# A change to a kernel

A Trainium2 kernel in Tile for eight cores. Each change is traced through the code before it is run; then its result is given, and at the end why.

## The inputs

From the reference program:

~~~python
kernel_name = 'mk_flamingo_gated_d2_seqx_r8_d5ba0e'
~~~

The reference program's inputs, by name, type and shape, before any split over the cores:

~~~text
x: bfloat16 [32, 64, 512]
ctx_4096: bfloat16 [32, 64, 512]
g_xattn: bfloat16 [2]
g_ffn: bfloat16 [2]
L0_xattn_Wq: bfloat16 [64, 64]
L0_xattn_bq: bfloat16 [64]
L0_xattn_Wk: bfloat16 [64, 64]
L0_xattn_bk: bfloat16 [64]
L0_xattn_Wv: bfloat16 [64, 64]
L0_xattn_bv: bfloat16 [64]
L0_xattn_Wo: bfloat16 [64, 64]
L0_xattn_bo: bfloat16 [64]
L0_ffn_route_w: bfloat16 [8, 512]
L0_ffn_A: bfloat16 [8, 16, 512]
L0_ffn_Bw: bfloat16 [8, 512, 16]
L1_xattn_Wq: bfloat16 [1536, 512]
L1_xattn_Wk: bfloat16 [384, 512]
L1_xattn_Wv: bfloat16 [384, 512]
L1_xattn_Wo: bfloat16 [512, 1536]
L1_ffn_router_w: bfloat16 [512, 16]
L1_ffn_router_b: bfloat16 [16]
L1_ffn_router_bias: bfloat16 [16]
L1_ffn_ew1: bfloat16 [16, 512, 128]
L1_ffn_eb1: bfloat16 [16, 128]
L1_ffn_ew2: bfloat16 [16, 512, 128]
L1_ffn_eb2: bfloat16 [16, 128]
L1_ffn_ew3: bfloat16 [16, 128, 512]
L1_ffn_eb3: bfloat16 [16, 512]
L1_ffn_sw1: bfloat16 [512, 256]
L1_ffn_sb1: bfloat16 [256]
L1_ffn_sw2: bfloat16 [512, 256]
L1_ffn_sb2: bfloat16 [256]
L1_ffn_sw3: bfloat16 [256, 512]
L1_ffn_sb3: bfloat16 [512]
~~~

## The kernel

This version passes the check below.

~~~python
import concourse.bass as bass
import concourse.tile as tile
from concourse import mybir
F = mybir.dt.float32
B = mybir.dt.bfloat16
A = mybir.AluOpType
ACT = mybir.ActivationFunctionType
X = mybir.AxisListType.X
BIG = -1.0e30
NS = 8
def input_shard_spec():
    r = ("core_a", "core_b", "hbm")
    return {"x": (r, None, None), "ctx_4096": (r, None, None)}
def windows(t, p0, p1, start, nblk, blk, width):
    v = t[p0:p1, start:start + width]
    ap = v.ap
    return bass.AP(v.tensor, v.offset, [ap[0], (blk, nblk), (1, width)])
def kernel(tc, ins, outs):
    nc = tc.nc
    V, S, G, T, SP = nc.vector, nc.scalar, nc.gpsimd, nc.tensor, nc.sync
    out = outs[0]
    from contextlib import ExitStack
    with ExitStack() as es:
        cp = es.enter_context(tc.sbuf_pool(name="const", bufs=1))
        wk = es.enter_context(tc.sbuf_pool(name="work", bufs=2))
        ps = es.enter_context(tc.psum_pool(name="ps", bufs=1))
        cur = [0]
        def bank():
            return ps.tile([128, 512], F, name="bank", tag=f"a{cur[0]}", bufs=4)
        def tbank():
            return ps.tile([128, 8, 128], B, name="tbank", tag=f"a{cur[0]}", bufs=4)
        share = {"qT": "kbd", "oT": "qbd", "pexp": "vm", "vT": "kpm", "pT": "kpm", "gb": "md", "x2": "xg", "rd": "ee0", "x3": "ee0", "x3T": "xT0", "vS": "ee1", "on": "ee2"}
        def wt(shape, dt, name, bufs=1):
            return wk.tile(shape, dt, name=name, tag=f"{share.get(name, name)}_{cur[0]}", bufs=bufs)
        with tc.block(schedule_with_timeline_sim=True):
            xb = cp.tile([128, 2, 512], B, name="xb")
            cb = cp.tile([128, 2, 512], B, name="cb")
            x_v = ins["x"].rearrange("(g b) c d -> (b c) g d", b=2)
            c_v = ins["ctx_4096"].rearrange("(g b) c d -> (b c) g d", b=2)
            w0 = cp.tile([64, 4, 64], B, name="w0")
            b0 = cp.tile([4, 64], B, name="b0")
            gts = cp.tile([128, 4], B, name="gts")
            SP.dma_start(out=xb[:], in_=x_v)
            S.dma_start(out=cb[:], in_=c_v)
            SP.dma_start(out=w0[:, 1, :], in_=ins["L0_xattn_Wk"][:, :])
            S.dma_start(out=w0[:, 0, :], in_=ins["L0_xattn_Wq"][:, :])
            SP.dma_start(out=b0[1:2, :], in_=ins["L0_xattn_bk"][:].unsqueeze(0))
            S.dma_start(out=b0[0:1, :], in_=ins["L0_xattn_bq"][:].unsqueeze(0))
            SP.dma_start(out=b0[2:3, :], in_=ins["L0_xattn_bv"][:].unsqueeze(0))
            S.preload_act_table_set("natural_log_exp_and_others")
            SP.dma_start(out=w0[:, 2, :], in_=ins["L0_xattn_Wv"][:, :])
            SP.dma_start(out=w0[:, 3, :], in_=ins["L0_xattn_Wo"][:, :])
            SP.dma_start(out=b0[3:4, :], in_=ins["L0_xattn_bo"][:].unsqueeze(0))
            SP.dma_start(out=gts[:, 0:2], in_=ins["g_xattn"][:].partition_broadcast(128))
            SP.dma_start(out=gts[:, 2:4], in_=ins["g_ffn"][:].partition_broadcast(128))
            rw0 = cp.tile([8, 512], B, name="rw0")
            SP.dma_start(out=rw0[:], in_=ins["L0_ffn_route_w"][:, :])
            bwn = cp.tile([128, 4, 8, 16], B, name="bwn")
            bwl = cp.tile([128, 8, 64], B, name="bwl")
            SP.dma_start(out=bwl[:], in_=ins["L0_ffn_Bw"].rearrange("e (p k) r -> p e (k r)", k=4))
            at = cp.tile([128, 4, 128], B, name="at")
            SP.dma_start_transpose(out=at[:], in_=ins["L0_ffn_A"].rearrange("e r d -> (e r) d"))
            ctxT = cp.tile([128, 4, 256], B, name="ctxT")
            SP.dma_start_transpose(out=ctxT[:], in_=ins["ctx_4096"].rearrange("b c d -> (b c) d"))
            rbias = cp.tile([128, 16], B, name="rbias")
            SP.dma_start(out=rbias[:], in_=ins["L1_ffn_router_bias"][:].partition_broadcast(128))
            rbc = cp.tile([16, 1], B, name="rbc")
            SP.dma_start(out=rbc[:], in_=ins["L1_ffn_router_bias"][:].unsqueeze(1))
            wkT = cp.tile([128, 4, 384], B, name="wkT")
            SP.dma_start_transpose(out=wkT[:], in_=ins["L1_xattn_Wk"][:, :])
            wvT = cp.tile([128, 4, 384], B, name="wvT")
            SP.dma_start_transpose(out=wvT[:], in_=ins["L1_xattn_Wv"][:, :])
            wqT = cp.tile([128, 4, 1536], B, name="wqT", tag="wqT")
            SP.dma_start_transpose(out=wqT[:], in_=ins["L1_xattn_Wq"][:, :])
            woT = cp.tile([96, 16, 512], B, name="woT", tag="woT")
            for h in range(16):
                SP.dma_start_transpose(out=woT[:, h, :], in_=ins["L1_xattn_Wo"][:, 96 * h:96 * h + 96])
            rw1 = cp.tile([128, 4, 16], B, name="rw1")
            SP.dma_start(out=rw1[:], in_=ins["L1_ffn_router_w"].rearrange("(p k) e -> p k e", k=4))
            rb = cp.tile([128, 16], B, name="rb")
            SP.dma_start(out=rb[:], in_=ins["L1_ffn_router_b"][:].partition_broadcast(128))
            ebn = cp.tile([18, 2, 128], B, name="ebn")
            for i in (0, 1):
                SP.dma_start(out=ebn[0:16, i, :], in_=ins[f"L1_ffn_eb{i+1}"][:, :])
                SP.dma_start(out=ebn[16:18, i, :], in_=ins[f"L1_ffn_sb{i+1}"][:].rearrange("(a b) -> a b", b=128))
            eb3 = cp.tile([17, 512], B, name="eb3")
            SP.dma_start(out=eb3[0:16, :], in_=ins["L1_ffn_eb3"][:, :])
            SP.dma_start(out=eb3[16:17, :], in_=ins["L1_ffn_sb3"][:].unsqueeze(0))
            sw = [cp.tile([128, 4, 256], B, name=f"sw{i}") for i in (1, 2)]
            for i in (0, 1):
                SP.dma_start(out=sw[i][:], in_=ins[f"L1_ffn_sw{i+1}"].rearrange("(p k) i -> p k i", k=4))
            sw3 = cp.tile([128, 2, 512], B, name="sw3")
            SP.dma_start(out=sw3[:], in_=ins["L1_ffn_sw3"].rearrange("(c p) d -> p c d", p=128))
            ew12 = [cp.tile([128, NS, 4, 128], B, name=f"ew{i+1}") for i in (0, 1)]
            ew3 = cp.tile([128, NS, 512], B, name="ew3")
            def load_expert(e, t1, t2, t3):
                for i, t in ((0, t1), (1, t2)):
                    SP.dma_start(out=t, in_=ins[f"L1_ffn_ew{i+1}"][bass.ds(e, 1)].rearrange("e (p k) i -> p (e k) i", k=4))
                SP.dma_start(out=t3, in_=ins["L1_ffn_ew3"][bass.ds(e, 1)].rearrange("e i d -> i (e d)"))
            ident = cp.tile([128, 128], B, name="ident")
            G.memset(ident[:], 1.0)
            G.affine_select(out=ident[:], in_=ident[:], pattern=[[-1, 128]], compare_op=A.is_equal, fill=0.0, base=0, channel_multiplier=1)
            m32 = cp.tile([32, 47], B, name="m32")
            G.memset(m32[:], 0.0)
            G.affine_select(out=m32[:], in_=m32[:], pattern=[[1, 47]], compare_op=A.is_ge, fill=BIG, base=0, channel_multiplier=-1)
            G.affine_select(out=m32[:], in_=m32[:], pattern=[[-1, 47]], compare_op=A.is_ge, fill=BIG, base=15, channel_multiplier=1)
            zer = cp.tile([128, 128], B, name="zer")
            G.memset(zer[:], 0.0)
            hblk = cp.tile([128, 4, 32], B, name="hblk")
            dblk = cp.tile([128, 4, 8], B, name="dblk")
            G.memset(hblk[:], 0.0)
            G.memset(dblk[:], 0.0)
            mask = cp.tile([128, 47], B, name="mask")
            negi = cp.tile([128, 32], B, name="negi")
            for j in range(4):
                r = slice(32 * j, 32 * j + 32)
                G.memset(hblk[r, j, :], 1.0)
                G.memset(dblk[r, j, :], 1.0)
            hmask = cp.tile([128, 4], F, name="hmask")
            gmask = cp.tile([128, 4], F, name="gmask")
            epsT = cp.tile([128, 1], F, name="epsT")
            def consts():
                V.memset(epsT[:], 1e-5)
                V.tensor_reduce(out=hmask[:], in_=ident[:].rearrange("p (q h d) -> p h q d", q=4, d=8), op=A.add, axis=mybir.AxisListType.XY)
                V.tensor_reduce(out=gmask[:], in_=ident[:].rearrange("p (g r) -> p g r", g=4), op=A.add, axis=X)
                for j in range(4):
                    r = slice(32 * j, 32 * j + 32)
                    V.tensor_copy(out=mask[r, :], in_=m32[:])
                    V.tensor_scalar(out=negi[r, :], in0=ident[r, r], scalar1=-1.0, scalar2=None, op0=A.mult)
            tg = cp.tile([128, 4], F, name="tg")
            w0T = cp.tile([128, 4, 128], B, name="w0T")
            G.memset(w0T[:], 0.0)
            bia = cp.tile([128, 4], F, name="bia")
            bkm = cp.tile([128, 4], F, name="bkm")
            def w0_prep():
                pw, pw2 = bank(), bank()
                for i in (1, 0):
                    for h in range(2):
                        T.matmul(pw[64 * h:64 * h + 64, 64 * i:64 * i + 64], lhsT=w0[:, i, :], rhs=ident[0:64, 0:64], start=True, stop=True, tile_position=(0, 64 * h))
                for h in range(2):
                    r = slice(64 * h, 64 * h + 64)
                    V.tensor_copy(out=w0T[r, 0:2, r], in_=pw[r, 0:128].rearrange("p (a b) -> p a b", a=2))
                for h in range(2):
                    T.matmul(pw2[64 * h:64 * h + 64, 256:260], lhsT=b0[:], rhs=ident[0:4, 0:4], start=True, stop=True, tile_position=(0, 64 * h))
                for i in (2, 3):
                    for h in range(2):
                        T.matmul(pw2[64 * h:64 * h + 64, 64 * i:64 * i + 64], lhsT=w0[:, i, :], rhs=ident[0:64, 0:64], start=True, stop=True, tile_position=(0, 64 * h))
                V.tensor_copy(out=bia[:], in_=pw2[:, 256:260])
                V.tensor_scalar(out=bkm[:], in0=gmask[:], scalar1=bia[:, 1:2], scalar2=None, op0=A.mult)
                for h in range(2):
                    r = slice(64 * h, 64 * h + 64)
                    V.tensor_copy(out=w0T[r, 2:4, r], in_=pw2[r, 128:256].rearrange("p (a b) -> p a b", a=2))
            ebT = cp.tile([128, 2, 18], F, name="ebT")
            hid = cp.tile([128, 4, 4, 128], B, name="hid")
            kT = cp.tile([96, 4, 4, 128], B, name="kT")
            SC = 8.0 ** -0.5
            RS = 96.0 ** -0.5
            mrep = mask[:].unsqueeze(1)
            mine = [cp.tile([128, 512], B, name=f"mine{P}") for P in range(2)]
            tbo = cp.tile([128, 1], F, name="tbo")
            rT = cp.tile([128, 4, 8], B, name="rT")
            bwT = cp.tile([128, 4, 128], B, name="bwT")
            def gate_prep():
                eg = cp.tile([128, 4], F, name="eg")
                V.tensor_scalar(out=eg[:], in0=gts[:], scalar1=20.0, scalar2=-20.0, op0=A.min, op1=A.max)
                S.activation(out=eg[:], in_=eg[:], func=ACT.Exp, scale=2.0)
                V.tensor_scalar(out=eg[:], in0=eg[:], scalar1=1.0, scalar2=None, op0=A.add)
                V.reciprocal(out=eg[:], in_=eg[:])
                V.tensor_scalar(out=tg[:], in0=eg[:], scalar1=-2.0, scalar2=1.0, op0=A.mult, op1=A.add)
                V.tensor_tensor(out=tbo[:], in0=bia[:, 3:4], in1=tg[:, 0:1], op=A.mult)
            def ffn_prep():
                pr = tbank()
                V.tensor_copy(out=bwn[:], in_=bwl[:].rearrange("p e (k r) -> p k e r", k=4))
                for k in range(4):
                    T.transpose(pr[:, 4 + (k // 2), 64 * (k % 2):64 * (k % 2) + 8], rw0[:, 128 * k:128 * k + 128], ident[0:8, 0:8])
                    T.transpose(pr[:, k, :], bwn[:, k, :, :].rearrange("p e r -> p (e r)"), ident[:])
                V.tensor_copy(out=bwT[:].rearrange("p a b -> p (a b)").rearrange("p (o k) -> p k o", k=4), in_=pr[:, 0:4, :])
                for k in range(4):
                    V.tensor_copy(out=rT[:, k, :], in_=pr[:, 4 + (k // 2), 64 * (k % 2):64 * (k % 2) + 8])
            def warm(rhs, n):
                b = bank()
                for _ in range(n):
                    T.matmul(b[:, 0:rhs.free_size()], lhsT=ident[:], rhs=rhs, start=True, stop=True)
            def layernorm(src):
                st = wt([128, 6], F, "st", 2)
                mv = wt([128, 2], F, "mv", 2)
                rs = wt([128, 1], F, "rs", 2)
                xn = wt([128, 512], B, "xn")
                V.bn_stats(out=st[:], in_=src)
                V.bn_aggr(out=mv[:], in_=st[:])
                S.activation(out=rs[:], in_=mv[:, 1:2], func=ACT.Ln, bias=epsT[:])
                S.activation(out=rs[:], in_=rs[:], func=ACT.Exp, scale=-0.5)
                V.tensor_scalar(out=xn[:], in0=src, scalar1=mv[:, 0:1], scalar2=rs[:], op0=A.subtract, op1=A.mult)
                return xn
            def layernorm_v(src):
                st = wt([128, 6], F, "st", 2)
                mv = wt([128, 2], F, "mv", 2)
                hv = wt([128, 1], F, "hv")
                y = wt([128, 2], F, "ny")
                xn = wt([128, 512], B, "xn")
                I = mybir.dt.int32
                V.bn_stats(out=st[:], in_=src)
                V.bn_aggr(out=mv[:], in_=st[:])
                V.tensor_scalar(out=hv[:], in0=mv[:, 1:2], scalar1=1e-5, scalar2=None, op0=A.add)
                V.tensor_scalar(out=y[:, 0:1].bitcast(I), in0=hv[:].bitcast(I), scalar1=1, scalar2=None, op0=A.logical_shift_right)
                V.tensor_scalar(out=y[:, 0:1].bitcast(I), in0=y[:, 0:1].bitcast(I), scalar1=-1, scalar2=0x5F3759DF, op0=A.mult, op1=A.add)
                V.tensor_scalar(out=hv[:], in0=hv[:], scalar1=-0.5, scalar2=None, op0=A.mult)
                for _ in range(3):
                    V.tensor_tensor(out=y[:, 1:2], in0=y[:, 0:1], in1=y[:, 0:1], op=A.mult)
                    V.tensor_tensor(out=y[:, 1:2], in0=y[:, 1:2], in1=hv[:], op=A.mult)
                    V.scalar_tensor_tensor(out=y[:, 0:1], in0=y[:, 1:2], scalar=1.5, in1=y[:, 0:1], op0=A.add, op1=A.mult)
                V.tensor_scalar(out=xn[:], in0=src, scalar1=mv[:, 0:1], scalar2=y[:, 0:1], op0=A.subtract, op1=A.mult)
                return xn
            def l0_attn(P):
                xn0 = xn0s[P]
                x1 = wt([128, 512], F, "x1")
                kp = wt([128, 576], B, "kp")
                vp = wt([128, 576], B, "vp")
                qp = wt([128, 560], B, "qp")
                md = wt([128, 4, 560], B, "md")
                kpm = wt([128, 4, 576], B, "kpm")
                qpm = wt([128, 4, 560], B, "qpm")
                for t in (kp, vp):
                    G.memset(t[:, 0:8], 0.0)
                    G.memset(t[:, 520:576], 0.0)
                G.memset(qp[:, 0:15], 0.0)
                G.memset(qp[:, 527:560], 0.0)
                G.memset(kpm[:, :, 0:8], 0.0)
                G.memset(kpm[:, :, 520:576], 0.0)
                G.memset(md[:, :, 0:15], 0.0)
                G.memset(md[:, :, 527:560], 0.0)
                pk, pv, pq = bank(), bank(), bank()
                T.matmul(pk[:], lhsT=w0T[:, 1, :], rhs=cb[:, P, :], start=True, stop=True)
                for g in range(4):
                    S.activation(out=kpm[:, g, 8:520], in_=pk[:], func=ACT.Identity, bias=bkm[:, g:g + 1], scale=gmask[:, g:g + 1])
                    if g == 1:
                        S.activation(out=kp[:, 8:520], in_=pk[:], func=ACT.Identity, bias=bia[:, 1:2])
                T.matmul(pq[:], lhsT=w0T[:, 0, :], rhs=xn0[:], start=True, stop=True)
                V.tensor_scalar(out=qp[:, 15:527], in0=pq[:], scalar1=bia[:, 0:1], scalar2=SC, op0=A.add, op1=A.mult)
                T.matmul(pv[:], lhsT=w0T[:, 2, :], rhs=cb[:, P, :], start=True, stop=True)
                kbd = wt([128, 18, 4, 32], B, "kbd")
                vm = wt([128, 18, 4, 32], B, "vm")
                qbd = wt([128, 16, 4, 32], B, "qbd")
                for h in range(4):
                    V.tensor_scalar(out=qbd[:, :, h, :], in0=qp[:, 15:527].rearrange("p (a b) -> p a b", b=32), scalar1=hmask[:, h:h + 1], scalar2=None, op0=A.mult)
                S.activation(out=vp[:, 8:520], in_=pv[:], func=ACT.Identity, bias=bia[:, 2:3])
                mx = wt([128, 4, 16], B, "mx")
                def s_stage(g):
                    for u in range(2):
                        sp = bank()
                        T.matmul(sp[:, 0:376], lhsT=ident[:], rhs=mrep.to_broadcast([128, 8, 47]), start=True, stop=False, skip_group_check=True)
                        for i in range(8):
                            ii = 8 * u + i
                            T.matmul(sp[:, 47 * i:47 * i + 47], lhsT=qbd[:, ii, :, :].rearrange("p a b -> p (a b)"),
                                     rhs=kpm[:, g, 32 * ii:32 * ii + 47], start=False, stop=(i == 7), skip_group_check=True)
                        us = slice(8 * u, 8 * u + 8)
                        V.tensor_reduce(out=mx[:, g, us], in_=sp[:, 0:376].rearrange("p (i s) -> p i s", s=47), op=A.max, axis=X)
                        G.tensor_tensor(out=md[:, g, 15 + 256 * u:271 + 256 * u].rearrange("p (a b) -> p a b", b=32), in0=mx[:, g, us].unsqueeze(2).to_broadcast([128, 8, 32]),
                                        in1=negi[:].unsqueeze(1).to_broadcast([128, 8, 32]), op=A.mult)
                def expand_k():
                    for h in range(4):
                        V.tensor_scalar(out=kbd[:, :, h, :], in0=kp[:].rearrange("p (a b) -> p a b", b=32), scalar1=hmask[:, h:h + 1], scalar2=None, op0=A.mult)
                def expand_q(g):
                    V.tensor_scalar(out=qpm[:, g, :], in0=qp[:], scalar1=gmask[:, g:g + 1], scalar2=None, op0=A.mult)
                def expand_v():
                    for h in range(4):
                        V.tensor_scalar(out=vm[:, :, h, :], in0=vp[:].rearrange("p (a b) -> p a b", b=32), scalar1=hmask[:, h:h + 1], scalar2=None, op0=A.mult)
                def t_stage(g):
                    ee = wt([128, 17, 47], B, f"ee{g}")
                    for j0, n in ((0, 8), (8, 9)):
                        st = bank()
                        T.matmul(st[:, 0:47 * n], lhsT=ident[:], rhs=mrep.to_broadcast([128, n, 47]), start=True, stop=False, skip_group_check=True)
                        for i in range(n):
                            j = j0 + i
                            T.matmul(st[:, 47 * i:47 * i + 47], lhsT=kbd[:, j, :, :].rearrange("p a b -> p (a b)"),
                                     rhs=qpm[:, g, 32 * j:32 * j + 47], start=False, stop=False, skip_group_check=True)
                        T.matmul(st[:, 0:47 * n], lhsT=hblk[:].rearrange("p a b -> p (a b)"), rhs=windows(md[:, g, :], 0, 128, 32 * j0, n, 32, 47), start=False, stop=True, skip_group_check=True)
                        S.activation(out=ee[:, j0:j0 + n, :].rearrange("p a b -> p (a b)"), in_=st[:, 0:47 * n], func=ACT.Exp)
                    return ee
                def v_stage(g, ee):
                    r = slice(32 * g, 32 * g + 32)
                    for j in range(17):
                        lo, hi = max(0, 32 * j - 15), min(512, 32 * j + 32)
                        o = 32 * j - 15
                        T.matmul(num[r, lo:hi], lhsT=vT[:, j, r], rhs=ee[:, j, lo - o:hi - o], start=False, stop=(j == 16), skip_group_check=True, tile_position=(0, 32 * g))
                    db = dblk[:].rearrange("p a b -> p (a b)")
                    T.matmul(den[r, :], lhsT=db, rhs=ee[:, 0:16, 15:47], start=True, stop=False, skip_group_check=True, tile_position=(0, 32 * g))
                    T.matmul(den[r, :].rearrange("p (a b) -> p a b", b=32)[:, :, 17:32], lhsT=db, rhs=ee[:, 1:17, 0:15], start=False, stop=True, skip_group_check=True, tile_position=(0, 32 * g))
                yield
                s_stage(0)
                yield
                expand_k()
                expand_q(0)
                s_stage(1)
                yield
                es_ = [t_stage(0)]
                yield
                expand_q(1)
                s_stage(2)
                yield
                es_.append(t_stage(1))
                yield
                expand_q(2)
                s_stage(3)
                yield
                es_.append(t_stage(2))
                yield
                expand_q(3)
                expand_v()
                vT = wt([128, 17, 128], B, "vT")
                for j0, n in ((0, 8), (8, 8), (16, 1)):
                    pt = tbank()
                    for j in range(n):
                        T.transpose(pt[:, j, :], vm[:, j0 + j, :, :].rearrange("p a b -> p (a b)"), ident[:])
                    S.copy(out=vT[:, j0:j0 + n, :], in_=pt[:, 0:n, :])
                yield
                es_.append(t_stage(3))
                xg = wt([128, 512], F, "xg")
                G.tensor_scalar(out=xg[:], in0=xb[:, P, :], scalar1=tbo[:], scalar2=None, op0=A.add)
                yield
                num, den = bank(), bank()
                T.matmul(num[:], lhsT=zer[:], rhs=cb[:, 0, :], start=True, stop=False, skip_group_check=True)
                for g in range(4):
                    v_stage(g, es_[g])
                    yield
                rd = wt([128, 512], F, "rd")
                S.activation(out=rd[:], in_=den[:], func=ACT.Ln)
                S.activation(out=rd[:], in_=rd[:], func=ACT.Exp, scale=-1.0)
                on = wt([128, 512], B, "on")
                V.tensor_tensor(out=on[:], in0=num[:], in1=rd[:], op=A.mult)
                po = bank()
                T.matmul(po[:], lhsT=w0T[:, 3, :], rhs=on[:], start=True, stop=True)
                V.scalar_tensor_tensor(out=x1[:], in0=po[:], scalar=tg[:, 0:1], in1=xg[:], op0=A.mult, op1=A.add)
                return x1
            def l0_ffn(P, x1):
                x2 = wt([128, 512], F, "x2")
                xn1 = layernorm(x1[:])
                pt = tbank()
                for k in range(4):
                    T.transpose(pt[:, k, :], xn1[:, 128 * k:128 * k + 128], ident[:])
                yield
                xT = wt([128, 4, 128], B, "xT0")
                V.tensor_copy(out=xT[:], in_=pt[:, 0:4, :])
                ph = bank()
                for k in range(4):
                    T.matmul(ph[:, 128:136], lhsT=xT[:, k, :], rhs=rT[:, k, :], start=(k == 0), stop=(k == 3))
                ph2 = bank()
                for k in range(4):
                    T.matmul(ph2[:, 0:128], lhsT=xT[:, k, :], rhs=at[:, k, :], start=(k == 0), stop=(k == 3))
                lg = wt([128, 8], F, "lg")
                V.tensor_copy(out=lg[:], in_=ph[:, 128:136])
                m1 = wt([128, 1], F, "m1")
                V.tensor_reduce(out=m1[:], in_=lg[:], op=A.max, axis=X)
                rw = wt([128, 8], F, "rw")
                V.scalar_tensor_tensor(out=rw[:], in0=lg[:], scalar=m1[:], in1=lg[:], op0=A.is_equal, op1=A.mult)
                wh = wt([128, 8, 16], B, "wh")
                V.tensor_tensor(out=wh[:], in0=ph2[:, 0:128].rearrange("p (e r) -> p e r", r=16), in1=rw[:].unsqueeze(2).to_broadcast([128, 8, 16]), op=A.mult)
                yield
                pt2 = tbank()
                T.transpose(pt2[:, 0, :], wh[:].rearrange("p a b -> p (a b)"), ident[:])
                whT = wt([128, 128], B, "whT")
                V.tensor_copy(out=whT[:], in_=pt2[:, 0, :])
                py = bank()
                T.matmul(py[:], lhsT=whT[:], rhs=bwT[:].rearrange("p a b -> p (a b)"), start=True, stop=True)
                V.scalar_tensor_tensor(out=x2[:], in0=py[:], scalar=tg[:, 2:3], in1=x1[:], op0=A.mult, op1=A.add)
                return x2
            def ctx_prep():
                V.tensor_copy(out=hid[:, :, :, 0:64], in_=ctxT[:].rearrange("p k (b s) -> p k b s", b=4))
                for v2 in range(2):
                    pk = bank()
                    for vv in range(2):
                        kv = 2 * v2 + vv
                        for k in range(4):
                            T.matmul(pk[0:96, 256 * vv:256 * vv + 256], lhsT=wkT[:, k, 96 * kv:96 * kv + 96], rhs=ctxT[:, k, :], start=(k == 0), stop=(k == 3))
                    S.copy(out=kT[:, 2 * v2:2 * v2 + 2, :, 0:64], in_=pk[0:96, :].rearrange("p (v b s) -> p v b s", v=2, b=4))
            def l1_attn(P, x2):
                x3 = wt([128, 512], F, "x3")
                xn2 = layernorm(x2[:])
                b0_ = 2 * P
                pt = tbank()
                for k in range(4):
                    T.transpose(pt[:, k, :], xn2[:, 128 * k:128 * k + 128], ident[:])
                V.tensor_copy(out=hid[:, :, b0_:b0_ + 2, 64:128], in_=pt[:, 0:4, :].rearrange("p k (b s) -> p k b s", b=2))
                yield
                lat = hid[:, :, b0_:b0_ + 2, 64:128]
                qT = wt([96, 2, 16, 64], B, "qT")
                vS = wt([128, 2, 384], B, "vS")
                pk = bank()
                for kv in range(4):
                    for k in range(4):
                        T.matmul(pk[0:96, 128 * kv:128 * kv + 128], lhsT=wkT[:, k, 96 * kv:96 * kv + 96], rhs=lat[:, k], start=(k == 0), stop=(k == 3))
                S.copy(out=kT[:, :, b0_:b0_ + 2, 64:128], in_=pk[0:96, :].rearrange("p (v b s) -> p v b s", v=4, b=2))
                for h4 in range(4):
                    pq = bank()
                    for hh in range(4):
                        h = 4 * h4 + hh
                        for k in range(4):
                            T.matmul(pq[0:96, 128 * hh:128 * hh + 128], lhsT=wqT[:, k, 96 * h:96 * h + 96], rhs=lat[:, k], start=(k == 0), stop=(k == 3))
                    (S.copy if h4 % 2 else V.tensor_copy)(out=qT[:, :, 4 * h4:4 * h4 + 4, :].rearrange("p b h q -> p h b q"), in_=pq[0:96, :].rearrange("p (h b q) -> p h b q", h=4, b=2))
                    yield
                for b in range(2):
                    pv = bank()
                    for k in range(4):
                        T.matmul(pv[:, 0:384], lhsT=hid[:, k, b0_ + b, :], rhs=wvT[:, k, :], start=(k == 0), stop=(k == 3))
                    (S.copy if b % 2 else V.tensor_copy)(out=vS[:, b, :], in_=pv[:, 0:384])
                oT = wt([96, 16, 128], B, "oT")
                pexps = wt([128, 2, 8, 128], B, "pexp")
                pTs = wt([128, 2, 8, 128], B, "pT")
                for b in range(2):
                    pexp, pT = pexps[:, b], pTs[:, b]
                    sm = wt([128, 8], F, "sm", 2)
                    nm = wt([128, 8], F, "nm", 2)
                    ri = wt([128, 8], F, "ri", 2)
                    yield
                    for u in range(2):
                        sc = bank()
                        for i in range(4):
                            ii = 4 * u + i
                            kv, hf = ii // 2, ii % 2
                            T.matmul(sc[:, 128 * i:128 * i + 128], lhsT=qT[:, b, 4 * kv + 2 * hf:4 * kv + 2 * hf + 2, :].rearrange("p h q -> p (h q)"),
                                     rhs=kT[:, kv, b0_ + b, :], start=True, stop=True)
                        us = slice(4 * u, 4 * u + 4)
                        V.tensor_reduce(out=nm[:, us], in_=sc[:].rearrange("p (i s) -> p i s", s=128), op=A.max, axis=X)
                        V.tensor_scalar(out=nm[:, us], in0=nm[:, us], scalar1=-RS, scalar2=None, op0=A.mult)
                        for i in range(4):
                            S.activation(out=pexp[:, 4 * u + i, :], in_=sc[:, 128 * i:128 * i + 128], func=ACT.Exp, scale=RS, bias=nm[:, 4 * u + i:4 * u + i + 1], accum_out=sm[:, 4 * u + i:4 * u + i + 1])
                        V.reciprocal(out=ri[:, us], in_=sm[:, us])
                        V.tensor_tensor(out=pexp[:, us, :], in0=pexp[:, us, :], in1=ri[:, us].unsqueeze(2).to_broadcast([128, 4, 128]), op=A.mult)
                    yield
                    pt = tbank()
                    for i in range(8):
                        T.transpose(pt[:, i, :], pexp[:, i, :], ident[:])
                    V.tensor_copy(out=pT, in_=pt[:])
                    yield
                    for k2 in range(2):
                        po = bank()
                        for v2 in range(2):
                            kv = 2 * k2 + v2
                            pr4 = pT[:, 2 * kv:2 * kv + 2, :].rearrange("p a q -> p (a q)")
                            T.matmul(po[0:96, 256 * v2:256 * v2 + 256], lhsT=vS[:, b, 96 * kv:96 * kv + 96], rhs=pr4, start=True, stop=True)
                        (S.copy if k2 else V.tensor_copy)(out=oT[:, 8 * k2:8 * k2 + 8, 64 * b:64 * b + 64], in_=po[0:96, :].rearrange("p (c q) -> p c q", q=64))
                yield
                py = bank()
                for c in range(16):
                    T.matmul(py[:], lhsT=oT[:, c, :], rhs=woT[:, c, :], start=(c == 0), stop=(c == 15))
                V.scalar_tensor_tensor(out=x3[:], in0=py[:], scalar=tg[:, 1:2], in1=x2[:], op0=A.mult, op1=A.add)
                return x3
            perm = cp.tile([18, 18], B, name="perm")
            idx = cp.tile([1, 17], mybir.dt.int32, name="idx")
            def rank_prep():
                tri = cp.tile([16, 16], F, name="tri")
                io = cp.tile([16, 16], F, name="io")
                ic = cp.tile([16, 1], B, name="ic")
                G.memset(tri[:], 1.0)
                G.affine_select(out=tri[:], in_=tri[:], pattern=[[-1, 16]], compare_op=A.is_gt, fill=0.0, base=0, channel_multiplier=1)
                G.iota(io[:], pattern=[[1, 16]], base=0, channel_multiplier=0, allow_small_or_imprecise_dtypes=True)
                G.iota(ic[:], pattern=[[0, 1]], base=0, channel_multiplier=1, allow_small_or_imprecise_dtypes=True)
                rbf = cp.tile([16, 1], F, name="rbf")
                c1 = cp.tile([16, 16], F, name="c1")
                c2 = cp.tile([16, 16], F, name="c2")
                rk = cp.tile([16, 1], F, name="rk")
                V.tensor_copy(out=rbf[:], in_=rbc[:])
                V.tensor_scalar(out=c1[:], in0=rbias[0:16, :], scalar1=rbf[:], scalar2=None, op0=A.is_gt)
                V.scalar_tensor_tensor(out=c2[:], in0=rbias[0:16, :], scalar=rbf[:], in1=tri[:], op0=A.is_equal, op1=A.mult)
                V.tensor_tensor(out=c1[:], in0=c1[:], in1=c2[:], op=A.add)
                V.tensor_reduce(out=rk[:], in_=c1[:], op=A.add, axis=X)
                V.tensor_copy(out=perm[:], in_=ident[0:18, 0:18])
                V.tensor_scalar(out=perm[0:16, 0:16], in0=io[:], scalar1=rk[:], scalar2=None, op0=A.is_equal)
                bf = cp.tile([1, 16], F, name="bf")
                m8 = cp.tile([1, 8], F, name="m8b")
                V.tensor_copy(out=bf[:], in_=rbias[0:1, :])
                V.max(out=m8[:], in_=bf[:])
                V.tensor_scalar(out=m8[:, 1:2], in0=m8[:, 1:2], scalar1=-1.01, scalar2=None, op0=A.add)
                V.tensor_scalar(out=bf[:], in0=bf[:], scalar1=m8[:, 1:2], scalar2=None, op0=A.is_ge)
                cn = cp.tile([1, 1], F, name="cn")
                V.tensor_reduce(out=cn[:], in_=bf[:], op=A.add, axis=X)
                V.tensor_copy(out=idx[:, 16:17], in_=cn[:])
                pi = bank()
                T.matmul(pi[0:1, 0:16], lhsT=ic[:], rhs=perm[0:16, 0:16], start=True, stop=True)
                V.tensor_copy(out=idx[:, 0:16], in_=pi[0:1, 0:16])
                for s in range(NS):
                    e = nc.values_load(idx[0:1, s:s + 1], engines={mybir.EngineType.SP}, min_val=0, max_val=15)
                    load_expert(e, ew12[0][:, s], ew12[1][:, s], ew3[:, s, :])
            def moe_prep():
                pb = bank()
                for i in (0, 1):
                    T.matmul(pb[:, 18 * i:18 * i + 18], lhsT=ebn[:, i, :], rhs=perm[:], start=True, stop=True)
                V.tensor_copy(out=ebT[:], in_=pb[:, 0:36].rearrange("p (a b) -> p a b", a=2))
            def gate_rows(out, lo, n, gT):
                for r in range(n):
                    T.matmul(out[:, 128 * r:128 * r + 128], lhsT=perm[0:16, lo + r:lo + r + 1].to_broadcast([16, 128]), rhs=gT[0:16, :], start=True, stop=True)
            def expert(ph, s1, hh, w1, w2, ei, x3T):
                for a, w in ((0, w1), (1, w2)):
                    for k in range(4):
                        T.matmul(ph[:, 128 * a:128 * a + 128], lhsT=w(k), rhs=x3T[:, k, :], start=(k == 0), stop=(k == 3))
                S.activation(out=s1, in_=ph[:, 0:128], func=ACT.Silu, bias=ebT[:, 0, ei:ei + 1])
                V.scalar_tensor_tensor(out=hh, in0=ph[:, 128:256], scalar=ebT[:, 1, ei:ei + 1], in1=s1, op0=A.add, op1=A.mult)
            engs = (mybir.EngineType.PE, mybir.EngineType.DVE, mybir.EngineType.Activation)
            many = []
            def more_experts(P, x3, x3T, gT):
                if not many:
                    many.append(nc.values_load(idx[0:1, 16:17], engines=set(engs) | {mybir.EngineType.SP}, min_val=0, max_val=16))
                with tc.If(many[0] > NS):
                    acc2, ph, pg = bank(), bank(), bank()
                    for s in range(NS, 16):
                        t1 = wt([128, 4, 128], B, "f1")
                        t2 = wt([128, 4, 128], B, "f2")
                        t3 = wt([128, 512], B, "f3")
                        e = nc.values_load(idx[0:1, s:s + 1], engines={mybir.EngineType.SP}, min_val=0, max_val=15)
                        load_expert(e, t1[:], t2[:], t3[:])
                        gate_rows(pg, s, 1, gT)
                        f4 = wt([128, 128], B, "f4")
                        f5 = wt([128, 128], B, "f5")
                        expert(ph, f4[:], f5[:], lambda k: t1[:, k, :], lambda k: t2[:, k, :], s, x3T)
                        V.tensor_tensor(out=f5[:], in0=f5[:], in1=pg[:, 0:128], op=A.mult)
                        T.matmul(acc2[:], lhsT=f5[:], rhs=t3[:], start=(s == NS), stop=(s == 15))
                    V.scalar_tensor_tensor(out=x3[:], in0=acc2[:], scalar=tg[:, 3:4], in1=x3[:], op0=A.mult, op1=A.add)
            def moe(P, x3):
                xn3 = (layernorm_v if P else layernorm)(x3[:])
                x3T = wt([128, 4, 128], B, "x3T")
                pt = tbank()
                for k in range(4):
                    T.transpose(pt[:, k, :], xn3[:].rearrange("p (d k) -> p k d", k=4)[:, k, :], ident[:])
                V.tensor_copy(out=x3T[:], in_=pt[:, 0:4, :])
                yield
                gT = wt([17, 128], B, "gT")
                V.memset(gT[:], 1.0)
                pl = bank()
                for k in range(4):
                    T.matmul(pl[:, 0:16], lhsT=x3T[:, k, :], rhs=rw1[:, k, :], start=(k == 0), stop=(k == 3))
                lg = wt([128, 16], F, "lg1")
                V.tensor_tensor(out=lg[:], in0=pl[:, 0:16], in1=rb[:], op=A.add)
                nm = wt([128, 1], F, "nm1")
                V.tensor_reduce(out=nm[:], in_=lg[:], op=A.max, axis=X)
                ssum = wt([128, 1], F, "ssum")
                pr1 = wt([128, 16], F, "pr1")
                if P == 0:
                    V.tensor_scalar(out=nm[:], in0=nm[:], scalar1=-1.0, scalar2=None, op0=A.mult)
                    S.activation(out=pr1[:], in_=lg[:], func=ACT.Exp, bias=nm[:])
                else:
                    V.tensor_scalar(out=nm[:], in0=nm[:], scalar1=-0.5, scalar2=None, op0=A.mult)
                    S.activation(out=lg[:], in_=lg[:], func=ACT.Tanh, scale=0.5, bias=nm[:])
                    V.tensor_scalar(out=pr1[:], in0=lg[:], scalar1=-1.0, scalar2=1.0, op0=A.mult, op1=A.add)
                    V.reciprocal(out=pr1[:], in_=pr1[:])
                    V.scalar_tensor_tensor(out=pr1[:], in0=lg[:], scalar=1.0, in1=pr1[:], op0=A.add, op1=A.mult)
                V.tensor_reduce(out=ssum[:], in_=pr1[:], op=A.add, axis=X)
                V.reciprocal(out=ssum[:], in_=ssum[:])
                scr = wt([128, 16], F, "scr")
                V.scalar_tensor_tensor(out=scr[:], in0=pr1[:], scalar=ssum[:], in1=rbias[:], op0=A.mult, op1=A.add)
                m8 = wt([128, 8], F, "m8")
                V.max(out=m8[:], in_=scr[:])
                gt = wt([128, 16], B, "gt")
                V.scalar_tensor_tensor(out=gt[:], in0=scr[:], scalar=m8[:, 1:2], in1=scr[:], op0=A.is_ge, op1=A.mult)
                yield
                pg = tbank()
                T.transpose(pg[0:16, 0, :], gt[:], ident[:])
                V.tensor_copy(out=gT[0:16, :], in_=pg[0:16, 0, :])
                gb = wt([128, NS, 128], B, "gb")
                for q in range(NS // 4):
                    pgb = bank()
                    gate_rows(pgb, 4 * q, 4, gT)
                    (S.copy if q % 2 else V.tensor_copy)(out=gb[:, 4 * q:4 * q + 4, :], in_=pgb[:].rearrange("p (a b) -> p a b", a=4))
                yield
                acc = bank()
                for e2 in range(1 + NS // 2):
                    ph = bank()
                    hh = wt([128, 2, 128], B, "hh", 3)
                    s1 = wt([128, 2, 128], B, "s1", 3)
                    for z in range(2):
                        s = 2 * e2 + z - 2
                        if s < 0:
                            w = [lambda k, a=a: sw[a][:, k, 128 * z:128 * z + 128] for a in range(2)]
                        else:
                            w = [lambda k, a=a: ew12[a][:, s, k, :] for a in range(2)]
                        expert(ph[:, 256 * z:256 * z + 256], s1[:, z, :], hh[:, z, :], w[0], w[1], s if s >= 0 else 18 + s, x3T)
                    if e2 > 0:
                        V.tensor_tensor(out=hh[:], in0=hh[:], in1=gb[:, 2 * e2 - 2:2 * e2, :], op=A.mult)
                    yield
                    for z in range(2):
                        s = 2 * e2 + z - 2
                        w3 = sw3[:, s + 2, :] if s < 0 else ew3[:, s, :]
                        T.matmul(acc[:], lhsT=hh[:, z, :], rhs=w3, start=(s == -2), stop=False)
                T.matmul(acc[:], lhsT=gT[:], rhs=eb3[:], start=False, stop=True)
                more_experts(P, x3, x3T, gT)
                V.scalar_tensor_tensor(out=mine[P][:], in0=acc[:], scalar=tg[:, 3:4], in1=x3[:], op0=A.mult, op1=A.add)
            def late():
                stack = ExitStack()
                seen = set()
                for i in reversed(nc.cur_bb.bb.instructions):
                    if i.engine in engs and i.engine not in seen:
                        seen.add(i.engine)
                        stack.enter_context(tc.issue_after(i))
                return stack
            def stream(P):
                x1 = yield from l0_attn(P)
                yield
                x2 = yield from l0_ffn(P, x1)
                yield
                x3 = yield from l1_attn(P, x2)
                yield
                yield from moe(P, x3)
            with tc.manual_schedule(engines={mybir.EngineType.DVE}):
                consts()
                xn0s = []
                for P in range(2):
                    cur[0] = P
                    xn0s.append(layernorm(xb[:, P, :]))
                cur[0] = 0
                w0_prep()
            gens = [stream(0), stream(1)]
            step = [0, 0]
            alive = [True, True]
            events = {4: gate_prep, 9: ffn_prep, 11: rank_prep, 17: ctx_prep, 24: moe_prep}
            LAG = 4
            def advance(P):
                if not alive[P]:
                    return
                cur[0] = P
                try:
                    next(gens[P])
                except StopIteration:
                    alive[P] = False
                step[P] += 1
                f = events.get(step[P]) if P == 0 else None
                if f:
                    with late():
                        f()
            while any(alive):
                advance(0)
                if step[0] > LAG or not alive[0]:
                    advance(1)
        every = [cp.tile([128, 8, 512], B, name=f"every{P}", tag=("wqT", "woT")[P]) for P in range(2)]
        ov = out.rearrange("(r h b) c d -> h (b c) r d", h=2, b=2)
        with tc.collective(replica_groups=[list(range(8))], shared_outs=[e[:] for e in every], sems=2) as cc:
            for P in range(2):
                cc.remote_dma_broadcast_einops(every[P][:], mine[P][:], remote_sem=cc.sems[P], repeat="R p f -> S p R f")
            for P in range(2):
                cc.wait_inc(cc.sems[P], 16, acquire=[every[P][:]])
        for P in range(2):
            (SP if P == 0 else S).dma_start(out=ov[P], in_=every[P][:])
~~~

## The check

Each version is built for the chip and then run in the instruction-level simulator with its race detector on. The run must end, and the outputs must be finite and agree with the reference within bounds. A version can fail by a data race, a semaphore race, a deadlock, NaN or inf, wrong values, a read of memory that it has not written, or a refusal by the build. The simulator fills memory that was never written with NaN and refuses most reads of bytes that still belong to an earlier tile. Tile gives a tile its slot at its first write; tiles of one tag take their slots in the order in which the code first writes them, while other ready work may be reordered; a deadlock over slots is found when the kernel is built.

## Change 1, to the kernel above

~~~diff
--- before.py
+++ after.py
@@ -72,9 +72,14 @@
             SP.dma_start_transpose(out=wvT[:], in_=ins["L1_xattn_Wv"][:, :])
             wqT = cp.tile([128, 4, 1536], B, name="wqT", tag="wqT")
             SP.dma_start_transpose(out=wqT[:], in_=ins["L1_xattn_Wq"][:, :])
+            woC = cp.tile([128, 12, 512], B, name="woC")
+            SP.dma_start_transpose(out=woC[:], in_=ins["L1_xattn_Wo"][:, :])
             woT = cp.tile([96, 16, 512], B, name="woT", tag="woT")
-            for h in range(16):
-                SP.dma_start_transpose(out=woT[:, h, :], in_=ins["L1_xattn_Wo"][:, 96 * h:96 * h + 96])
+            for j in range(3):
+                for i in range(4):
+                    h0 = next(h for h in range(4) if (3 * h + j) % 4 == i)
+                    c0 = (3 * h0 + j) // 4
+                    SP.dma_start(out=woT[32 * j:32 * j + 32, h0:h0 + 13:4, :], in_=woC[32 * i:32 * i + 32, c0:c0 + 10:3, :])
             rw1 = cp.tile([128, 4, 16], B, name="rw1")
             SP.dma_start(out=rw1[:], in_=ins["L1_ffn_router_w"].rearrange("(p k) e -> p k e", k=4))
             rb = cp.tile([128, 16], B, name="rb")
~~~

### Trace

1. Hunk, in order. It adds `woC`, a bf16 tile [128, 12, 512] with a new tag in the bufs=1 `const` pool. It adds one whole-matrix transpose of `L1_xattn_Wo` into it on SP. It drops 16 per-head transposes into `woT` and adds 12 plain SP DMAs from `woC` into `woT`, over partition blocks j and i, head slices `h0:h0+13:4` and column slices `c0:c0+10:3`. No PSUM bank or explicit semaphore changes.

2. Transpose shape. The old slice `[:, 96*h:96*h+96]` filled [96, 512], so Wo is [512, 1536]. Its transpose has 1536 rows of 512, and 1536 = 12·128. The retained `wqT` load turns [1536, 512] into [128, 4, 1536], and `wqT[:, k, 96*h...]` is used as feature block k. By that convention woC[p, c, d] = Wo[d, 128c+p]. The dtype is 2 bytes, the destination is SBUF, 128 is a multiple of 16, and SP is an HWDGE issuer, as the Trainium skill's DMA page demands for transposes.

3. Required content: woT[q, h, d] = Wo[d, 96h+q]. With q = 32j+r the column is 32(3h+j)+r. For b = 3h+j, that column sits in woC at partition block b mod 4 and column b // 4.
First trip, j=0, i=0: h0=0, c0=0. Heads 0,4,8,12 take columns 0,3,6,9. Head 4 needs b=12, hence block 0, column 3: equal.
j=0, i=1: 3h mod 4 = 1 gives h0=3, b=9, c0=2. Heads 3,7,11,15 take columns 2,5,8,11. Head 15 needs b=45, block 1, column 11: equal.
Middle, j=1, i=2: h0=3, b=10, c0=2. Head 7 has b=22, block 2, column 5: equal.
Last, j=2, i=3: h0=3, b=11, c0=2. Head 15 has b=47, block 3, column 11: equal.

4. Are all cells covered? For fixed j, multiplication by 3 permutes residues mod 4, so `next` always finds a head and the four i give distinct h0. Three j times four i times four heads is 48 blocks, exactly 3·16. Slice ends reach at most 16 and 12, both in bounds. The generator's `h` stays local.

5. Operand form: each side is [32, 4, 512]. Partition comes from dim 0 alone, the middle step stays inside a partition, and the last dim is a contiguous 1 KiB run. The destination partitions 32j differ from the source's 32i, which a DMA may do.

6. Can a copy read `woC` before the transpose lands? Both are on SP, and issue order gives no completion order. Here both touch the tile `woC`, so Tile records a read-after-write and emits the completion wait. `T.matmul(py[:], ..., rhs=woT[:, c, :])` likewise depends on the 12 writers.

7. Do these waits block SP for ever? For their data the copies await only a transpose whose input is DRAM; later loads such as `rw1` and the experts are merely delayed. All transposes remain on the SP stream, so there is no second crossbar stream.

8. Alias: `every[1]` takes tag `woT`, 8192 bytes in a 16384-byte slot. Its release follows the py matmuls, which follow the copies, which follow the woC transpose. `woC` has its own tag and never gives its slot away.

9. Space, bytes per partition, padded to 32. Const before: inputs through wvT 17120; wqT 12288; woT 16384; rw1, rb, ebn, eb3 1696; sw and sw3 6144; ew1, ew2, ew3 24576; ident through epsT and tg 1216; w0T, bia, bkm, ebT 1248; hid, kT 8192; mine, tbo, rT, bwT, eg 3200; perm, idx and rank tiles 640. Sum 92704.
Work per stream: statistics and xn 1216; x1, kp, vp, qp 5472; md, kpm, qpm 13568; kbd, vm, qbd 13312; mx 128; ee0..ee3 6848; xg, xT0 3072; small L0 and attention tiles 800; gate tiles with gT 576; hh, s1 3072; f1..f5 3584. Sum 51648, doubled 103296, plus hv and ny for stream 1: 103360.
Total before 196064; with woC's 12288, 208352. The Trainium skill's SBUF page gives 224−16 KiB, about 208 KiB, leaving about 4,500. It fits, though narrowly.

10. Weighing: mapping, coverage, bounds and ordering all close. The riskiest new access is the SP copy reading `woC`, closed by Tile's dependency on `out=woC[:]`; the remaining doubt is the margin of about 4,500 bytes. The forecast is that the version will pass.

Verdict before the run: it passes the check (chance of passing: 87 in 100).

### Result

The version passed the check.

## Why change 1 passed

A near version deadlocked:

~~~text
concourse.bass_interp.DeadlockException: Deadlock detected!
Tile woT_143 (needed by I-144, InstDMACopy from kernel.py::82) is waiting for a slot of tag 'woT' (without tag= or offset=, a tile's tag is its name) of pool 'const' (bufs=1); all of that tag's slots are held by woC_141.
If the tiles on a line above must be live at the same time, raise bufs= for their tag or give some of them another tag.
Core 0, ins I-1643, InstMatmult from kernel.py::450 deadlocked waiting for instruction I-149, InstDMACopy from kernel.py::82 to complete in instruction I-1643
[cut]
~~~

From that version to this one:

~~~diff
--- before.py
+++ after.py
@@ -73,7 +73,7 @@
             wqT = cp.tile([128, 4, 1536], B, name="wqT", tag="wqT")
             SP.dma_start_transpose(out=wqT[:], in_=ins["L1_xattn_Wq"][:, :])
-            woC = cp.tile([128, 12, 512], B, name="woC", tag="woT")
+            woC = cp.tile([128, 12, 512], B, name="woC")
             SP.dma_start_transpose(out=woC[:], in_=ins["L1_xattn_Wo"][:, :])
-            woT = cp.tile([96, 16, 512], B, name="woT")
+            woT = cp.tile([96, 16, 512], B, name="woT", tag="woT")
             for j in range(3):
                 for i in range(4):
~~~

The place that could most easily break is `woC`'s slot. Each of the 12 copies reads `woC` and writes `woT`, so both tiles are live together. The `const` pool has `bufs=1`, so one tag holds one tile at a time.

The near version put `woC` under `tag="woT"` and left `woT` untagged. As the message states, an untagged tile's tag is its name, so both competed for the single `woT` slot. `woC_141` held it. `woT_143` needed it at its first write, I-144, likely the first of the copies. That copy reads `woC`, which can be released only after all its readers. The cycle closes, and the message's matmul waiting on I-149 is downstream of it.

The passing line `woC = cp.tile([128, 12, 512], B, name="woC")` gives `woC` its own tag; `tag="woT"` on `woT` equals its default and changes nothing. The message supplies the rule. The extra slot fits: 208352 of about 212,800 bytes.

The data is right because column 32(3h+j)+r of Wo lies at block (3h+j) mod 4, column (3h+j)//4 of `woC`, as the slices select. Tile orders copies after the transpose and matmuls after the copies. Behaviour on a chip: not run.

The trace in hindsight. Step 8 decided it: "`woC` has its own tag", so the copies can hold source and destination together. It did not spell out that an untagged tile takes its name as tag, the point on which the near version failed. Steps 3 and 4 recount correctly: 3·4·4 = 48 blocks, with slice ends at most 16 and 12. Step 9 recounts to 92704 + 103360 = 196064, then 208352, leaving about 4,500. The pass settles that margin for the build. It also settles the layout in step 2, inferred there from the `wqT` use, as far as the simulator models it.

To carry over. When a staging tile is added whose copy feeds another tile, check that the two do not share a tag in a `bufs=1` pool, counting an untagged tile's name as its tag. Then check that the separate slot fits in SBUF.
